# A change to a kernel

A Trainium2 kernel in Tile for eight cores. Each change is traced through the code before it is run; then its result is given, and at the end why.

## The inputs

From the reference program:

~~~python
kernel_name = 'mk_seq_postln_d1_jaxref_r8_0e9e3f'
~~~

The reference program's inputs, by name, type and shape, before any split over the cores:

~~~text
L0_attn_x: bfloat16 [4, 1024, 256]
L0_attn_Wq: bfloat16 [256, 2048]
L0_attn_Wk: bfloat16 [256, 512]
L0_attn_Wv: bfloat16 [256, 512]
L0_attn_Wo: bfloat16 [2048, 256]
L0_ffn_gate_w: bfloat16 [8, 256]
L0_ffn_w_up: bfloat16 [704, 256]
L0_ffn_w_gate: bfloat16 [704, 256]
L0_ffn_w_down: bfloat16 [256, 704]
L0_ffn_up_A: bfloat16 [8, 16, 256]
L0_ffn_up_B: bfloat16 [8, 704, 16]
L0_ffn_gate_A: bfloat16 [8, 16, 256]
L0_ffn_gate_B: bfloat16 [8, 704, 16]
L0_ffn_down_A: bfloat16 [8, 16, 704]
L0_ffn_down_B: bfloat16 [8, 256, 16]
~~~

## The kernel

This version passes the check below.

~~~python
from contextlib import ExitStack
import ml_dtypes
import numpy as np
import concourse.bass as bass
import concourse.tile as tile
from concourse import mybir
BF = mybir.dt.bfloat16
F32 = mybir.dt.float32
U32 = mybir.dt.uint32
H16 = mybir.dt.float16
ACT = mybir.ActivationFunctionType
ALU = mybir.AluOpType
AX = mybir.AxisListType
EN = mybir.EngineType
SCALE = 1.0 / float(np.sqrt(128.0))
NEG = -1e30
EPS = 1e-5
def input_shard_spec():
    return {"L0_attn_x": (("core_a", "core_b"), None, None)}
def _masks():
    r = np.arange(128)[:, None] % 64
    j = np.arange(64)[None, :]
    cur = np.where(j <= r, 0.0, NEG)
    prev = np.where(j > r, 0.0, NEG)
    none = np.full((128, 64), NEG)
    even = np.concatenate([cur, prev], 1)
    odd = np.concatenate([prev, cur], 1)
    first = np.concatenate([cur, none], 1)
    norm = np.concatenate([even, even, odd, odd], 1)
    firsts = np.concatenate([np.concatenate([first, first, odd, odd], 1), norm], 0)
    return norm.astype(ml_dtypes.bfloat16), firsts.astype(ml_dtypes.bfloat16)
def kernel(tc, ins, outs):
    nc = tc.nc
    x = ins["L0_attn_x"][0]
    Wq, Wk, Wv, Wo = (ins["L0_attn_" + n] for n in ("Wq", "Wk", "Wv", "Wo"))
    g = lambda n: ins["L0_ffn_" + n]
    out = outs[0][:, :, :].flatten_outer_dims()
    pid = nc.partition_id()
    par = pid % 2
    norm, firsts = _masks()
    c_mask = nc.inline_tensor(norm, name="c_mask")
    c_first = nc.inline_tensor(firsts, name="c_first")
    c_ident = nc.inline_tensor(np.eye(128).astype(ml_dtypes.bfloat16), name="c_ident")
    c_ident2 = nc.inline_tensor(np.tile(np.eye(64), (2, 2)).astype(ml_dtypes.bfloat16), name="c_ident2")
    c_identh = nc.inline_tensor(np.eye(128).astype(np.float16), name="c_identh")
    c_identf = nc.inline_tensor(np.eye(128).astype(np.float32), name="c_identf")
    c_iota = nc.inline_tensor(np.tile((np.arange(128) // 16)[None, :], (128, 1)).astype(np.float16), name="c_iota")
    osel = np.zeros((8, 2, 8), np.float32)
    for p in range(8):
        osel[p, :, p ^ 1] = 1.0
    c_osel = nc.inline_tensor(osel.reshape(16, 8), name="c_osel")
    groups = [list(range(8))]
    with ExitStack() as es:
        P1 = es.enter_context(tc.tile_pool(name="p1", bufs=1))
        W = es.enter_context(tc.tile_pool(name="work", bufs=2))
        W3 = es.enter_context(tc.tile_pool(name="work3", bufs=3))
        PB = es.enter_context(tc.tile_pool(name="psb", bufs=2, space=bass.MemoryType.PSUM))
        PS = es.enter_context(tc.tile_pool(name="pss", bufs=4, space=bass.MemoryType.PSUM))
        def big():
            return PB.tile([128, 1024], F32, name="big", tag="big")
        def small(dt=F32):
            return PS.tile([128, 512 if dt == F32 else 1024], dt, name="small" + str(dt)[-4:], tag="small")
        es.enter_context(tc.manual_schedule(engines={EN.PE, EN.Activation, EN.DVE, EN.Pool}))
        xs = P1.tile([128, 5, 256], BF, name="xs")
        ident = P1.tile([128, 128], BF, name="ident")
        ident2 = P1.tile([128, 128], BF, name="ident2")
        wk = P1.tile([128, 2, 512], BF, name="wk")
        wq = P1.tile([128, 2, 2048], BF, name="wq")
        wv = P1.tile([128, 2, 512], BF, name="wv")
        maskf = P1.tile([128, 512], BF, name="maskf")
        mask = P1.tile([128, 512], BF, name="mask")
        identh = P1.tile([128, 128], H16, name="identh")
        warm = P1.tile([128, 512], BF, name="warm")
        nc.vector.memset(warm[:], 0.0)
        tiny = P1.tile([128, 1], F32, name="tiny")
        nc.vector.memset(tiny[:], 0.0)
        Wr = lambda w: w.rearrange("(c p) n -> p c n", p=128)
        nc.sync.dma_start(out=xs[:, 0, :], in_=x[384:512, :])
        nc.scalar.dma_start(out=ident[:], in_=c_ident[:, :])
        nc.sync.dma_start(out=xs[:, 1:5, :], in_=x[bass.ds(par * 512, 512), :].rearrange("(t p) d -> p t d", p=128))
        nc.scalar.dma_start(out=wk[:], in_=Wr(Wk[:, :]))
        nc.scalar.dma_start(out=wq[:, :, 0:512], in_=Wr(Wq[:, 0:512]))
        nc.scalar.activation(out=tiny[:], in_=tiny[:], func=ACT.Exp)
        nc.sync.dma_start(out=maskf[:], in_=c_first[bass.ds(par * 128, 128), :])
        nc.sync.dma_start(out=ident2[:], in_=c_ident2[:, :])
        nc.sync.dma_start(out=wq[:, :, 512:1024], in_=Wr(Wq[:, 512:1024]))
        nc.sync.dma_start(out=wv[:], in_=Wr(Wv[:, :]))
        nc.sync.dma_start(out=mask[:], in_=c_mask[:, :])
        nc.sync.dma_start(out=wq[:, :, 1024:1536], in_=Wr(Wq[:, 1024:1536]))
        nc.sync.dma_start(out=identh[:], in_=c_identh[:, :])
        nc.sync.dma_start(out=wq[:, :, 1536:2048], in_=Wr(Wq[:, 1536:2048]))
        ubs = P1.tile([64, 8, 11, 16], BF, name="ubs")
        gbs = P1.tile([64, 8, 11, 16], BF, name="gbs")
        for t, n in ((ubs, "up_B"), (gbs, "gate_B")):
            nc.sync.dma_start(out=t[:].rearrange("p e l r -> p e (l r)"),
                              in_=g(n).rearrange("e (p l) r -> p e (l r)", l=11))
        dbs = P1.tile([64, 8, 4, 16], BF, name="dbs")
        nc.sync.dma_start(out=dbs[:].rearrange("p e l r -> p e (l r)"),
                          in_=g("down_B").rearrange("e (p l) r -> p e (l r)", l=4))
        wo = P1.tile([128, 16, 256], BF, name="wo")
        nc.sync.dma_start(out=wo[:], in_=Wo[:, :].rearrange("(h p) n -> p h n", p=128))
        gws = P1.tile([8, 256], BF, name="gws")
        nc.sync.dma_start(out=gws[:], in_=g("gate_w")[:, :])
        wds = P1.tile([128, 3, 64], BF, name="wds")
        nc.sync.dma_start(out=wds[:, 0:2, :], in_=g("w_down")[:, 640:704].rearrange("(c p) h -> p c h", p=128))
        nc.sync.dma_start(out=wds[:, 2, :], in_=g("down_A").rearrange("e r h -> (e r) h")[:, 640:704])
        identf = P1.tile([128, 128], F32, name="identf")
        nc.sync.dma_start(out=identf[:], in_=c_identf[:, :])
        iota = P1.tile([128, 128], H16, name="iota")
        nc.sync.dma_start(out=iota[:], in_=c_iota[:, :])
        oselt = P1.tile([2, 8], F32, name="oselt")
        nc.sync.dma_start(out=oselt[:], in_=c_osel[bass.ds(pid * 2, 2), :])
        mhalf = P1.tile([128, 4], F32, name="mhalf")
        nc.gpsimd.memset(mhalf[:], -0.5)
        eb9 = P1.tile([2, 1], F32, name="eb9")
        nc.gpsimd.memset(eb9[:], float(np.e))
        def evac(e, o, i):
            if e == "a":
                nc.scalar.copy(out=o, in_=i)
            else:
                nc.vector.tensor_copy(out=o, in_=i)
        mm = nc.tensor.matmul
        wps = big()
        for _ in range(8):
            mm(wps[:, 0:512], warm[:, 0:128], warm[:], start=True, stop=True, skip_group_check=True)
        xT = P1.tile([128, 2, 640], BF, name="xT")
        for c in range(2):
            ps = small(BF)
            for t in range(5):
                nc.tensor.transpose(ps[:, t * 128:(t + 1) * 128], xs[:, t, c * 128:(c + 1) * 128], ident[:])
            evac("av"[c], xT[:, c, :], ps[:, 0:640])
        kT = P1.tile([128, 4, 832], H16, name="kT")
        vA = P1.tile([128, 4, 512], H16, name="vA")
        vB = P1.tile([128, 4, 512], H16, name="vB")
        qT = P1.tile([128, 4, 8, 4, 64], H16, name="qT")
        def kproj(h):
            def f(e):
                ps = small()
                for c in range(2):
                    mm(ps[:], wk[:, c, h * 128:(h + 1) * 128], xT[:, c, 128:640], start=c == 0, stop=c == 1)
                pv = ps[:].rearrange("p (m a j) -> p m a j", m=4, a=2)
                evac("a", kT[:, h, 0:256].rearrange("p (m j) -> p m j", m=4), pv[:, :, 0, :])
                evac("v", kT[:, h, 320:576].rearrange("p (m j) -> p m j", m=4), pv[:, :, 1, :])
            return f
        def khalo(e):
            ps = small()
            for h in range(4):
                for c in range(2):
                    mm(ps[:, h * 64:(h + 1) * 64], wk[:, c, h * 128:(h + 1) * 128], xT[:, c, 64:128],
                       start=c == 0, stop=c == 1)
            evac(e, kT[:, :, 256:320], ps[:, 0:256].rearrange("p (h j) -> p h j", h=4))
        def kpair(h, n):
            if n % 2 == 0:
                o, st = (n // 2) * 64, 256
            else:
                o, st = ((n - 1) // 2) * 64, 320
            return kT[:, h, o:o + 2 * st].rearrange("p (a b) -> p a b", a=2)[:, :, 0:64]
        def vproj(m):
            def f(e):
                ps = small()
                for c in range(2):
                    mm(ps[:], xT[:, c, (m + 1) * 128:(m + 2) * 128], wv[:, c, :], start=c == 0, stop=c == 1)
                if m >= 0:
                    evac(e, vA[:, m, :], ps[:])
                    nc.gpsimd.tensor_copy(out=vB[0:64, m, :], in_=vA[0:64, m, :])
                    if m < 3:
                        nc.gpsimd.tensor_copy(out=vB[64:128, m + 1, :], in_=vA[64:128, m, :])
                else:
                    evac(e, vB[64:128, 0, :], ps[64:128, :])
            return f
        def qproj(h, r):
            def f(e):
                hq = h * 4 + r
                ps = small()
                for c in range(2):
                    mm(ps[:], wq[:, c, hq * 128:(hq + 1) * 128], xT[:, c, 128:640], start=c == 0, stop=c == 1)
                o, i = qT[:, h, :, r, :], ps[:].rearrange("p (n j) -> p n j", n=8)
                if e == "a":
                    nc.scalar.mul(out=o, in_=i, mul=SCALE)
                else:
                    nc.vector.tensor_scalar(out=o, in0=i, scalar1=SCALE, scalar2=None, op0=ALU.mult)
            return f
        wuT = P1.tile([128, 2, 704], BF, name="wuT")
        wgT = P1.tile([128, 2, 704], BF, name="wgT")
        wdT = P1.tile([128, 6, 256], BF, name="wdT")
        daT = P1.tile([128, 6, 128], BF, name="daT")
        ubT = P1.tile([128, 704], BF, name="ubT")
        gbT = P1.tile([128, 704], BF, name="gbT")
        dbT = P1.tile([128, 256], BF, name="dbT")
        aaT = P1.tile([128, 2, 2, 128], BF, name="aaT")
        gwT = P1.tile([128, 2, 8], BF, name="gwT")
        nc.sync.dma_start_transpose(out=wuT[:], in_=g("w_up")[:, :])
        nc.sync.dma_start_transpose(out=wgT[:], in_=g("w_gate")[:, :])
        for i, n in enumerate(("up_A", "gate_A")):
            nc.sync.dma_start_transpose(out=aaT[:, i, :, :], in_=g(n).rearrange("e r h -> (e r) h"))
        nc.sync.dma_start_transpose(out=wdT[:, 0:5, :], in_=g("w_down")[:, 0:640])
        nc.sync.dma_start_transpose(out=daT[:, 0:5, :], in_=g("down_A").rearrange("e r h -> (e r) h")[:, 0:640])
        def prep_d(e):
            ps = small(BF)
            for o in (0, 64):
                for c in range(3):
                    nc.tensor.transpose(ps[o:o + 64, c * 128:(c + 1) * 128], wds[:, c, :], ident[:])
            evac(e, wdT[:, 5, :], ps[:, 0:256])
            evac(e, daT[:, 5, :], ps[:, 256:384])
        srs = {}
        def prep_b0(s, d, L):
            sr = P1.tile([64, L, 8, 16], BF, name="sr" + d.name)
            nc.gpsimd.tensor_copy(out=sr[:].rearrange("p l e r -> p e l r"), in_=s[:])
            srs[d.name] = sr
        def prep_b(d, L):
            def f(e):
                sr = srs[d.name]
                ps = small(BF)
                for l in range(L):
                    nc.tensor.transpose(ps[:, l * 64:(l + 1) * 64], sr[:, l, :, :].rearrange("p e r -> p (e r)"), ident[0:64, 0:64])
                evac(e, d[:].rearrange("p (q l) -> p q l", l=L), ps[:, 0:L * 64].rearrange("p (l q) -> p q l", l=L))
            return f
        def prep_g(e):
            ps = small(BF)
            for c in range(2):
                nc.tensor.transpose(ps[:, c * 8:(c + 1) * 8], gws[:, c * 128:(c + 1) * 128], ident[0:8, 0:8])
            evac(e, gwT[:], ps[:, 0:16].rearrange("p (c e) -> p c e", c=2))
        aT = P1.tile([128, 16, 512], H16, name="aT")
        units = [(hf, h) for hf in range(2) for h in range(4)]
        St, Nm, Ex, Sm, Pn_, PT_, O_ = ({} for _ in range(7))
        def att_s(u):
            hf, h = units[u]
            S = St[u] = big()
            for b in range(2):
                mk = maskf if (hf == 0 and b == 0) else mask
                hb = slice(b * 64, (b + 1) * 64)
                mm(S[:, b * 512:(b + 1) * 512], ident2[hb, :], mk[hb, :], start=True, stop=True, skip_group_check=True)
            for t in range(8):
                n, rp = hf * 4 + t // 2, t % 2
                mm(S[:, t * 128:(t + 1) * 128].rearrange("p (a b) -> p a b", a=2),
                   qT[:, h, n, rp * 2:rp * 2 + 2, :].rearrange("p a b -> p (a b)"),
                   kpair(h, n), start=False, stop=True, skip_group_check=True)
        def att_r(u):
            nm = Nm[u] = W3.tile([128, 8], F32, name="nm")
            nc.vector.tensor_reduce(out=nm[:], in_=St[u][:].rearrange("p (t k) -> p t k", t=8), axis=AX.X, op=ALU.max, negate=True)
        def att_x(u, a, b):
            if a == 0:
                Ex[u] = W3.tile([128, 8, 128], H16, name="Pt")
                Sm[u] = W3.tile([128, 8], F32, name="sm")
            for t in range(a, b):
                nc.scalar.activation(out=Ex[u][:, t, :], in_=St[u][:, t * 128:(t + 1) * 128], func=ACT.Exp,
                                     bias=Nm[u][:, t:t + 1], scale=1.0, accum_out=Sm[u][:, t:t + 1])
        def att_n(u, split=8):
            rc = W3.tile([128, 8], F32, name="rc")
            Pn = Pn_[u] = W3.tile([128, 8, 128], H16, name="Pn")
            nc.vector.reciprocal(out=rc[:], in_=Sm[u][:])
            for eng, ts in ((nc.gpsimd, slice(8 - split, 8)), (nc.vector, slice(0, 8 - split))):
                w = ts.stop - ts.start
                if w:
                    eng.tensor_tensor(out=Pn[:, ts, :], in0=Ex[u][:, ts, :],
                                      in1=rc[:, ts].unsqueeze(2).to_broadcast([128, w, 128]), op=ALU.mult)
        def att_t(u):
            pp = PT_[u] = small(H16)
            for t in range(8):
                nc.tensor.transpose(pp[:, t * 128:(t + 1) * 128], Pn_[u][:, t, :], identh[:])
        def att_e(u):
            pp = PT_[u]
            PT = PT_[u] = W3.tile([128, 4, 256], H16, name="PT")
            nc.vector.tensor_copy(out=PT[:].rearrange("p a b -> p (a b)"), in_=pp[:])
        def att_v(u):
            hf, h = units[u]
            O_[u] = [small() for _ in range(2)]
            for b in range(2):
                for i in range(2):
                    n = hf * 4 + b * 2 + i
                    v = vA[:, (n - 1) // 2, :] if n % 2 else vB[:, n // 2, :]
                    mm(O_[u][b][:, i * 256:(i + 1) * 256], v[:, h * 128:(h + 1) * 128], PT_[u][:, b * 2 + i, :], start=True, stop=True)
        def att_g(u, es_="av"):
            hf, h = units[u]
            for b in range(2):
                n0 = hf * 4 + b * 2
                evac(es_[b], aT[:, h * 4:(h + 1) * 4, n0 * 64:(n0 + 2) * 64].rearrange("p r (n j) -> p n r j", n=2),
                     O_[u][b][:].rearrange("p (n r j) -> p n r j", n=2, r=4))
        yh = P1.tile([128, 4, 256], H16, name="yh")
        yT = P1.tile([128, 2, 512], H16, name="yT")
        mT = P1.tile([128, 2, 512], H16, name="mT")
        md = P1.tile([128, 512], H16, name="md")
        m8 = P1.tile([128, 4, 8], F32, name="m8")
        lmx = P1.tile([2, 2], F32, name="lmx")
        both = P1.tile([2, 2, 2], F32, name="both")
        ones2 = P1.tile([2, 128], F32, name="ones2")
        nc.vector.memset(ones2[:], 1.0)
        ones1 = P1.tile([128, 1], F32, name="ones1")
        nc.vector.memset(ones1[:], 1.0)
        eb8 = P1.tile([128, 8], F32, name="eb8")
        nc.gpsimd.memset(eb8[:], float(np.e))
        eP = P1.tile([128, 4, 2], F32, name="eP")
        z = P1.tile([128, 2, 2, 512], BF, name="z")
        st = {}
        def ln_s(tag, r):
            n = r.shape[1]
            bs = W.tile([128, n, 6], F32, name="bs" + tag)
            for t in range(n):
                nc.vector.bn_stats(out=bs[:, t, :], in_=r[:, t, :])
            return bs
        def ln_t(tag, bs):
            n = bs.shape[1]
            ag = W.tile([128, n, 2], F32, name="ag" + tag)
            for t in range(n):
                nc.vector.bn_aggr(out=ag[:, t, :], in_=bs[:, t, :])
            ve = W.tile([128, n], F32, name="ve" + tag)
            nc.vector.tensor_scalar(out=ve[:], in0=ag[:, :, 1], scalar1=EPS, scalar2=None, op0=ALU.add)
            rs = W.tile([128, n], F32, name="rs" + tag)
            nc.gpsimd.tensor_tensor(out=rs[:], in0=ve[:], in1=mhalf[:, 0:n], op=ALU.pow)
            return ag, rs
        def ln_b(r, ag, rs, o, t):
            nc.vector.tensor_scalar(out=o, in0=r[:, t, :], scalar1=ag[:, t, 0:1], scalar2=rs[:, t:t + 1],
                                    op0=ALU.subtract, op1=ALU.mult)
        def wo_p(p, a, b):
            if a == 0:
                st["wo", p] = small()
            ps = st["wo", p]
            for hq in range(a, b):
                for t in range(2):
                    ts = slice((p * 2 + t) * 128, (p * 2 + t + 1) * 128)
                    mm(ps[:, t * 256:(t + 1) * 256], aT[:, hq, ts], wo[:, hq, :], start=hq == 0 and t == 0, stop=hq == 15,
                       skip_group_check=True)
        def post_a(p):
            r = W.tile([128, 2, 256], F32, name="r1")
            nc.vector.tensor_tensor(out=r[:], in0=st["wo", p][:].rearrange("p (t d) -> p t d", t=2),
                                    in1=xs[:, p * 2 + 1:p * 2 + 3, :], op=ALU.add)
            st["ln", p] = r
        def post_a1(p):
            st["bs", p] = ln_s("1", st["ln", p])
        def post_a2(p):
            st["ln", p] = (st["ln", p], *ln_t("1", st["bs", p]))
        def post_b(p):
            for t in range(2):
                ln_b(*st["ln", p], yh[:, p * 2 + t, :], t)
        def post_c(p):
            ps = small(H16)
            for t in range(2):
                for c in range(2):
                    nc.tensor.transpose(ps[:, c * 256 + t * 128:c * 256 + (t + 1) * 128], yh[:, p * 2 + t, c * 128:(c + 1) * 128], identh[:])
            nc.scalar.copy(out=yT[:, :, p * 256:(p + 1) * 256], in_=ps[:, 0:512].rearrange("p (c j) -> p c j", c=2))
        def post_d0(p):
            ps = st["lg", p] = small()
            for t in range(2):
                ts = slice((p * 2 + t) * 128, (p * 2 + t + 1) * 128)
                for c in range(2):
                    mm(ps[:, t * 8:(t + 1) * 8], yT[:, c, ts], gwT[:, c, :], start=c == 0, stop=c == 1)
        def post_d(p):
            ps = st["lg", p]
            i8 = W.tile([128, 2, 8], U32, name="i8")
            lg = ps[:, 0:16].rearrange("p (t e) -> p t e", t=2)
            for t in range(2):
                nc.vector.max(out=m8[:, p * 2 + t, :], in_=lg[:, t, :])
            for t in range(2):
                nc.vector.max_index(out=i8[:, t, :], in_max=m8[:, p * 2 + t, :], in_values=lg[:, t, :])
            idf = W.tile([128, 2, 2], F32, name="idf")
            nc.vector.tensor_copy(out=idf[:], in_=i8[:, :, 0:2])
            oh = W.tile([128, 4, 128], H16, name="oh")
            for t in range(2):
                for k in range(2):
                    nc.vector.tensor_scalar(out=oh[:, k * 2 + t, :], in0=iota[:], scalar1=idf[:, t, k:k + 1], scalar2=2.0,
                                            op0=ALU.is_equal, op1=ALU.mult)
            st["oh", p] = oh
        def post_e(p):
            oh = st["oh", p]
            hs = slice(p * 256, (p + 1) * 256)
            sm = small()
            ps, pt = sm[:, 0:256].bitcast(H16), sm[:, 256:512]
            for i in range(4):
                nc.tensor.transpose(ps[:, i * 128:(i + 1) * 128], oh[:, i, :], identh[:])
            for t in range(2):
                nc.tensor.transpose(pt[0:2, t * 128:(t + 1) * 128], m8[:, p * 2 + t, 0:2], identf[:])
            nc.scalar.copy(out=mT[:, :, hs], in_=ps[:, 0:512].rearrange("p (k j) -> p k j", k=2))
            nc.vector.tensor_tensor(out=md[:, hs], in0=mT[:, 1, hs], in1=mT[:, 0, hs], op=ALU.subtract)
            st["pt", p] = pt
        def post_m(p):
            nc.vector.tensor_reduce(out=lmx[:, p:p + 1], in_=st["pt", p][0:2, 0:256], axis=AX.X, op=ALU.max)
        def post_z0(p):
            hs = slice(p * 256, (p + 1) * 256)
            ps = st["z", p] = small()
            for i in range(2):
                for c in range(2):
                    mm(ps[:, i * 256:(i + 1) * 256], aaT[:, i, c, :], yT[:, c, hs], start=c == 0, stop=c == 1)
        def post_z(p):
            hs = slice(p * 256, (p + 1) * 256)
            pv = st["z", p][:].rearrange("p (i j) -> p i j", i=2)
            for k, m in enumerate((mT[:, 0, hs], md[:, hs])):
                nc.vector.tensor_tensor(out=z[:, :, k, hs], in0=pv, in1=m.unsqueeze(1).to_broadcast([128, 2, 256]), op=ALU.mult)
        hT = P1.tile([128, 2, 2, 5, 256], BF, name="hT")
        hl = P1.tile([128, 2, 256], BF, name="hl")
        cP = P1.tile([128, 4, 2], F32, name="cP")
        ug = {}
        def up0(p, g, part=(0, 1)):
            hs = slice(p * 256, (p + 1) * 256)
            if 0 in part:
                if g < 2:
                    t = big()
                    ug[p, g] = (t[:, 0:512], t[:, 512:1024])
                else:
                    ug[p, g] = (small()[:, :], small()[:, :])
            for i in part:
                o, wT = ug[p, g][i], (wuT, wgT)[i]
                for jj in range(2):
                    j = g * 2 + jj
                    oo = o[:, jj * 256:(jj + 1) * 256]
                    for c in range(2):
                        if j < 5:
                            mm(oo, wT[:, c, j * 128:(j + 1) * 128], yT[:, c, hs], start=c == 0 and jj == 0, stop=c == 1, skip_group_check=True)
                        else:
                            for k in range(2):
                                mm(oo[k * 64:(k + 1) * 64, :], wT[:, c, 640:704], yT[:, c, hs], start=False, stop=c == 1, skip_group_check=True)
        def up0z(p, g):
            hs = slice(p * 256, (p + 1) * 256)
            for i, bT in enumerate((ubT, gbT)):
                o = ug[p, g][i]
                for jj in range(2):
                    j = g * 2 + jj
                    oo = o[:, jj * 256:(jj + 1) * 256]
                    if j < 5:
                        mm(oo, bT[:, j * 128:(j + 1) * 128], z[:, i, 0, hs], start=False, stop=True, skip_group_check=True)
                    else:
                        for k in range(2):
                            mm(oo[k * 64:(k + 1) * 64, :], bT[:, 640:704], z[:, i, 0, hs], start=False, stop=True, skip_group_check=True)
                        mm(oo[64:128, :], bT[:, 640:704], z[:, i, 1, hs], start=False, stop=True, skip_group_check=True)
        def up1(p, g):
            hs = slice(p * 256, (p + 1) * 256)
            for i, bT in enumerate((ubT, gbT)):
                for jj in range(2 if g < 2 else 1):
                    j = g * 2 + jj
                    mm(ug[p, g][i][:, jj * 256:(jj + 1) * 256], bT[:, j * 128:(j + 1) * 128], z[:, i, 1, hs],
                       start=False, stop=True, skip_group_check=True)
        def act(p, g, k):
            u, gg = ug[p, g]
            n = 256 if (g == 2 and k == 1) else 512
            su = W3.tile([128, 512], BF, name="su")
            nc.scalar.activation(out=su[:, 0:n], in_=u[:, 0:n], func=ACT.Silu)
            if g < 2:
                nc.vector.tensor_tensor(out=hT[:, p, k, g * 2:g * 2 + 2, :].rearrange("p a b -> p (a b)"), in0=gg, in1=su[:], op=ALU.mult)
            else:
                nc.vector.tensor_tensor(out=hT[:, p, k, 4, :], in0=gg[:, 0:256], in1=su[:, 0:256], op=ALU.mult)
                if k == 0:
                    nc.vector.tensor_tensor(out=hl[:, p, :], in0=gg[:, 256:512], in1=su[:, 256:512], op=ALU.mult)
        zk = P1.tile([128, 2, 2, 256], BF, name="zk")
        def down_a(p):
            hs = slice(p * 256, (p + 1) * 256)
            da = [small() for _ in range(2)]
            for k in range(2):
                for j in range(5):
                    mm(da[k][:, 0:256], daT[:, j, :], hT[:, p, k, j, :], start=j == 0, stop=False)
            for k in range(2):
                mm(da[k][:, 0:256], daT[k * 64:(k + 1) * 64, 5, :], hl[k * 64:(k + 1) * 64, p, :], start=False, stop=True)
            for k in range(2):
                nc.vector.tensor_tensor(out=zk[:, p, k, :], in0=da[k][:, 0:256], in1=mT[:, k, hs], op=ALU.mult)
        def down_b(p, t):
            ps = st["dn", p, t] = [small() for _ in range(2)]
            ts = slice(t * 128, (t + 1) * 128)
            for k in range(2):
                for j in range(5):
                    mm(ps[k][:, 0:256], hT[:, p, k, j, ts], wdT[:, j, :], start=j == 0, stop=False)
            for k in range(2):
                mm(ps[k][:, 0:256], hl[k * 64:(k + 1) * 64, p, ts], wdT[k * 64:(k + 1) * 64, 5, :], start=False, stop=False)
            for k in range(2):
                mm(ps[k][:, 0:256], zk[:, p, k, ts], dbT[:], start=False, stop=True)
        def down_c(p, t):
            ps = st["dn", p, t]
            tt = p * 2 + t
            r = W.tile([128, 1, 256], F32, name="r2")
            nc.vector.scalar_tensor_tensor(out=r[:, 0, :], in0=ps[1][:, 0:256], scalar=cP[:, tt, 1:2], in1=yh[:, tt, :], op0=ALU.mult, op1=ALU.add)
            nc.vector.scalar_tensor_tensor(out=r[:, 0, :], in0=ps[0][:, 0:256], scalar=cP[:, tt, 0:1], in1=r[:, 0, :], op0=ALU.mult, op1=ALU.add)
            st["l2", p, t] = (r, *ln_t("2", ln_s("2", r)))
        kproj(0)("a")
        khalo("v")
        for r in range(4):
            qproj(0, r)("av"[r % 2])
        att_s(0)
        att_r(0)
        kproj(1)("a")
        att_x(0, 0, 2)
        qproj(1, 0)("v")
        qproj(1, 1)("a")
        att_x(0, 2, 5)
        qproj(1, 2)("v")
        qproj(1, 3)("v")
        fill = [vproj(-1), vproj(0), vproj(1), kproj(2)] + [qproj(2, r) for r in range(4)]
        fill += [vproj(2), vproj(3), kproj(3)] + [qproj(3, r) for r in range(4)]
        fill += [prep_g, prep_b(ubT, 11), prep_b(gbT, 11), prep_b(dbT, 4), prep_d]
        def nf(e):
            if fill:
                fill.pop(0)(e)
        for i in range(8):
            if i > 1:
                att_t(i - 2)
            if i > 0:
                att_n(i - 1, {1: 2, 6: 4}.get(i, 8))
            if i > 1:
                att_e(i - 2)
            if i < 7:
                att_s(i + 1)
                att_r(i + 1)
            att_x(i, 5 if i == 0 else 0, 8 if i == 0 else 3)
            if i < 2:
                nf("v")
                nf("a")
            if i == 6:
                post_a(0)
                post_a1(0)
            if i == 7:
                post_a2(0)
            if i > 0:
                att_x(i, 3, 8)
            if i > 1:
                att_v(i - 2)
            if i == 7:
                post_b(0)
                post_c(0)
            if i > 1:
                att_g(i - 2, "aa" if i > 5 else "av")
            if i == 4:
                wo_p(0, 0, 8)
            if i == 5:
                wo_p(0, 8, 12)
                wo_p(0, 12, 16)
            if i == 7:
                wo_p(1, 0, 4)
                post_d0(0)
            if i < 2:
                nf("v")
                nf("a")
                nf("v")
                nf("a")
                nf("v")
                if i == 0:
                    nf("a")
            else:
                nf("v")
            if i == 2:
                prep_b0(ubs, ubT, 11)
            if i == 3:
                prep_b0(gbs, gbT, 11)
                prep_b0(dbs, dbT, 4)
        att_t(6)
        att_n(7, 4)
        att_e(6)
        nc.scalar.activation(out=tiny[:], in_=tiny[:], func=ACT.Silu)
        post_d(0)
        post_z0(0)
        wo_p(1, 4, 8)
        att_v(6)
        att_g(6, "aa")
        att_t(7)
        att_e(7)
        post_e(0)
        up0(0, 0, (0,))
        att_v(7)
        att_g(7, "aa")
        post_z(0)
        post_m(0)
        wo_p(1, 8, 12)
        up0(0, 0, (1,))
        up0z(0, 0)
        wo_p(1, 12, 16)
        post_a(1)
        post_a1(1)
        post_a2(1)
        act(0, 0, 0)
        up0(0, 1)
        up0z(0, 1)
        post_b(1)
        post_c(1)
        act(0, 1, 0)
        up1(0, 0)
        up0(0, 2, (0,))
        post_d0(1)
        post_d(1)
        act(0, 0, 1)
        up0(0, 2, (1,))
        post_z0(1)
        up1(0, 1)
        post_e(1)
        act(0, 1, 1)
        up0z(0, 2)
        post_z(1)
        act(0, 2, 0)
        post_m(1)
        up0(1, 0)
        up1(0, 2)
        act(0, 2, 1)
        def bcast2(v, o):
            dg = W.tile([2, 2], F32, name="dg")
            nc.vector.tensor_scalar(out=dg[:], in0=identf[0:2, 0:2], scalar1=v, scalar2=None, op0=ALU.mult)
            mm(o, ones2[:], dg[:], start=True, stop=True)
        nc.vector.tensor_tensor(out=both[:, 0, 0:1], in0=lmx[:, 0:1], in1=lmx[:, 1:2], op=ALU.max)
        ps = small()
        bcast2(both[:, 0, 0:1], ps[:, 0:2])
        up0z(1, 0)
        dP = P1.tile([128, 4, 2], F32, name="dP")
        nc.vector.tensor_tensor(out=dP[:], in0=m8[:, :, 0:2], in1=ps[:, 0:2].unsqueeze(1).to_broadcast([128, 4, 2]), op=ALU.subtract)
        nc.gpsimd.tensor_tensor(out=eP[:].rearrange("p t k -> p (t k)"), in0=eb8[:], in1=dP[:].rearrange("p t k -> p (t k)"), op=ALU.pow)
        act(1, 0, 0)
        up0(1, 1)
        up0z(1, 1)
        ps = small()
        for t in range(4):
            mm(ps[0:2, 0:1], eP[:, t, :], ones1[:], start=t == 0, stop=t == 3)
        nc.vector.tensor_copy(out=both[:, 0, 1:2], in_=ps[0:2, 0:1])
        every = P1.tile([2, 8, 2], F32, name="every")
        with tc.collective(replica_groups=groups, shared_outs=[every[:]], sems=1) as cc:
            (recv,) = cc.sems
            cc.remote_dma_broadcast_einops(every[:], both[:, 0, :], remote_sem=recv, repeat="R p f -> S p R f")
            act(1, 1, 0)
            down_a(0)
            up1(1, 0)
            act(1, 0, 1)
            up0(1, 2)
            up0z(1, 2)
            act(1, 2, 0)
            up1(1, 1)
            act(1, 1, 1)
            cc.wait_inc(recv, 16, acquire=[every[:]])
        ot = P1.tile([2, 2, 8], F32, name="ot")
        nc.vector.tensor_tensor(out=ot[:], in0=every[:].rearrange("p r f -> p f r"), in1=oselt[:].unsqueeze(1).to_broadcast([2, 2, 8]), op=ALU.mult)
        nc.vector.tensor_reduce(out=both[:, 1, :], in_=ot[:], axis=AX.X, op=ALU.add)
        dm = P1.tile([2, 1], F32, name="dm")
        nc.vector.tensor_scalar(out=dm[:], in0=both[:, 1, 0:1], scalar1=both[:, 0, 0:1], scalar2=80.0, op0=ALU.subtract, op1=ALU.min)
        fe = P1.tile([2, 1], F32, name="fe")
        nc.gpsimd.tensor_tensor(out=fe[:], in0=eb9[:], in1=dm[:], op=ALU.pow)
        up1(1, 2)
        act(1, 2, 1)
        tot = P1.tile([2, 1], F32, name="tot")
        nc.vector.scalar_tensor_tensor(out=tot[:], in0=both[:, 1, 1:2], scalar=fe[:], in1=both[:, 0, 1:2], op0=ALU.mult, op1=ALU.add)
        cf = P1.tile([2, 1], F32, name="cf")
        nc.vector.reciprocal(out=cf[:], in_=tot[:])
        mine = [P1.tile([128, 256], BF, name="mine%d" % t) for t in range(4)]
        allo = [P1.tile([128, 8, 256], BF, name="allo%d" % t) for t in range(4)]
        with tc.collective(replica_groups=groups, shared_outs=[a[:] for a in allo], sems=4) as cc:
            def send(p, t):
                tt = p * 2 + t
                ln_b(*st["l2", p, t], mine[tt][:], 0)
                cc.remote_dma_broadcast_einops(allo[tt][:], mine[tt][:], remote_sem=cc.sems[tt], repeat="R p f -> S p R f")
            down_b(0, 0)
            ps = small()
            bcast2(cf[:], ps[:, 0:2])
            nc.vector.tensor_tensor(out=cP[:], in0=eP[:], in1=ps[:, 0:2].unsqueeze(1).to_broadcast([128, 4, 2]), op=ALU.mult)
            down_c(0, 0)
            down_b(0, 1)
            down_c(0, 1)
            send(0, 0)
            down_a(1)
            send(0, 1)
            down_b(1, 0)
            down_c(1, 0)
            down_b(1, 1)
            down_c(1, 1)
            send(1, 0)
            send(1, 1)
            for tt in range(4):
                cc.wait_inc(cc.sems[tt], 16, acquire=[allo[tt][:]])
                nc.sync.dma_start(out=out[:, :].rearrange("(r t p) d -> t p r d", r=8, t=4)[tt], in_=allo[tt][:])
~~~

## The check

Each version is built for the chip and then run in the instruction-level simulator with its race detector on. The run must end, and the outputs must be finite and agree with the reference within bounds. A version can fail by a data race, a semaphore race, a deadlock, NaN or inf, wrong values, a read of memory that it has not written, or a refusal by the build. The simulator fills memory that was never written with NaN and refuses most reads of bytes that still belong to an earlier tile. Tile gives a tile its slot at its first write; tiles of one tag take their slots in the order in which the code first writes them, while other ready work may be reordered; a deadlock over slots is found when the kernel is built.

## Change 1, to the kernel above

~~~diff
--- before.py
+++ after.py
@@ -489,8 +489,10 @@
         for i in range(8):
             if i > 1:
                 att_t(i - 2)
+            if i == 7:
+                post_a2(0)
             if i > 0:
-                att_n(i - 1, {1: 2, 6: 4}.get(i, 8))
+                att_n(i - 1, {1: 2, 6: 4, 7: 4}.get(i, 8))
             if i > 1:
                 att_e(i - 2)
             if i < 7:
@@ -503,25 +505,16 @@
             if i == 6:
                 post_a(0)
                 post_a1(0)
-            if i == 7:
-                post_a2(0)
             if i > 0:
                 att_x(i, 3, 8)
             if i > 1:
                 att_v(i - 2)
-            if i == 7:
-                post_b(0)
-                post_c(0)
-            if i > 1:
                 att_g(i - 2, "aa" if i > 5 else "av")
             if i == 4:
                 wo_p(0, 0, 8)
             if i == 5:
                 wo_p(0, 8, 12)
                 wo_p(0, 12, 16)
-            if i == 7:
-                wo_p(1, 0, 4)
-                post_d0(0)
             if i < 2:
                 nf("v")
                 nf("a")
@@ -537,30 +530,36 @@
             if i == 3:
                 prep_b0(gbs, gbT, 11)
                 prep_b0(dbs, dbT, 4)
+        while fill:
+            nf("a")
+        post_b(0)
         att_t(6)
         att_n(7, 4)
         att_e(6)
-        nc.scalar.activation(out=tiny[:], in_=tiny[:], func=ACT.Silu)
-        post_d(0)
-        post_z0(0)
-        wo_p(1, 4, 8)
+        wo_p(1, 0, 4)
+        post_c(0)
         att_v(6)
         att_g(6, "aa")
         att_t(7)
         att_e(7)
-        post_e(0)
-        up0(0, 0, (0,))
+        post_d0(0)
+        post_d(0)
+        wo_p(1, 4, 8)
         att_v(7)
         att_g(7, "aa")
+        post_z0(0)
+        up0(0, 0, (0,))
+        post_e(0)
+        nc.scalar.activation(out=tiny[:], in_=tiny[:], func=ACT.Silu)
+        wo_p(1, 8, 12)
         post_z(0)
-        post_m(0)
-        wo_p(1, 8, 12)
-        up0(0, 0, (1,))
-        up0z(0, 0)
         wo_p(1, 12, 16)
         post_a(1)
         post_a1(1)
         post_a2(1)
+        post_m(0)
+        up0(0, 0, (1,))
+        up0z(0, 0)
         act(0, 0, 0)
         up0(0, 1)
         up0z(0, 1)
@@ -576,28 +575,33 @@
         post_z0(1)
         up1(0, 1)
         post_e(1)
+        post_z(1)
         act(0, 1, 1)
         up0z(0, 2)
-        post_z(1)
         act(0, 2, 0)
+        up0(1, 0)
+        up0z(1, 0)
         post_m(1)
-        up0(1, 0)
-        up1(0, 2)
-        act(0, 2, 1)
         def bcast2(v, o):
             dg = W.tile([2, 2], F32, name="dg")
             nc.vector.tensor_scalar(out=dg[:], in0=identf[0:2, 0:2], scalar1=v, scalar2=None, op0=ALU.mult)
             mm(o, ones2[:], dg[:], start=True, stop=True)
         nc.vector.tensor_tensor(out=both[:, 0, 0:1], in0=lmx[:, 0:1], in1=lmx[:, 1:2], op=ALU.max)
+        up1(0, 2)
+        act(0, 2, 1)
         ps = small()
         bcast2(both[:, 0, 0:1], ps[:, 0:2])
-        up0z(1, 0)
+        act(1, 0, 0)
+        up0(1, 1)
+        up0z(1, 1)
         dP = P1.tile([128, 4, 2], F32, name="dP")
         nc.vector.tensor_tensor(out=dP[:], in0=m8[:, :, 0:2], in1=ps[:, 0:2].unsqueeze(1).to_broadcast([128, 4, 2]), op=ALU.subtract)
         nc.gpsimd.tensor_tensor(out=eP[:].rearrange("p t k -> p (t k)"), in0=eb8[:], in1=dP[:].rearrange("p t k -> p (t k)"), op=ALU.pow)
-        act(1, 0, 0)
-        up0(1, 1)
-        up0z(1, 1)
+        act(1, 1, 0)
+        up1(1, 0)
+        act(1, 0, 1)
+        up0(1, 2)
+        up0z(1, 2)
         ps = small()
         for t in range(4):
             mm(ps[0:2, 0:1], eP[:, t, :], ones1[:], start=t == 0, stop=t == 3)
@@ -606,15 +610,12 @@
         with tc.collective(replica_groups=groups, shared_outs=[every[:]], sems=1) as cc:
             (recv,) = cc.sems
             cc.remote_dma_broadcast_einops(every[:], both[:, 0, :], remote_sem=recv, repeat="R p f -> S p R f")
-            act(1, 1, 0)
-            down_a(0)
-            up1(1, 0)
-            act(1, 0, 1)
-            up0(1, 2)
-            up0z(1, 2)
             act(1, 2, 0)
             up1(1, 1)
             act(1, 1, 1)
+            up1(1, 2)
+            act(1, 2, 1)
+            down_a(0)
             cc.wait_inc(recv, 16, acquire=[every[:]])
         ot = P1.tile([2, 2, 8], F32, name="ot")
         nc.vector.tensor_tensor(out=ot[:], in0=every[:].rearrange("p r f -> p f r"), in1=oselt[:].unsqueeze(1).to_broadcast([2, 2, 8]), op=ALU.mult)
@@ -623,8 +624,6 @@
         nc.vector.tensor_scalar(out=dm[:], in0=both[:, 1, 0:1], scalar1=both[:, 0, 0:1], scalar2=80.0, op0=ALU.subtract, op1=ALU.min)
         fe = P1.tile([2, 1], F32, name="fe")
         nc.gpsimd.tensor_tensor(out=fe[:], in0=eb9[:], in1=dm[:], op=ALU.pow)
-        up1(1, 2)
-        act(1, 2, 1)
         tot = P1.tile([2, 1], F32, name="tot")
         nc.vector.scalar_tensor_tensor(out=tot[:], in0=both[:, 1, 1:2], scalar=fe[:], in1=both[:, 0, 1:2], op0=ALU.mult, op1=ALU.add)
         cf = P1.tile([2, 1], F32, name="cf")
~~~

### Trace

1. Hunks in order.
 - Loop head: `post_a2(0)` moves ahead of `att_n(6)` at i=7, and the split for i=7 goes from 8 to 4 (Pool/DVE shares of `Pn`).
 - Loop body: `post_b(0)`, `post_c(0)`, `wo_p(1, 0, 4)` and `post_d0(0)` leave i=7; `att_v` and `att_g` now share one `if i > 1`.
 - After the loop: `while fill`, then the p=0 chain re-ordered (tags small and big, `tiny`, `yT`, `mT`, `z`).
 - p=1 start: `post_z(1)` earlier, `up0z(1, 0)` beside `up0(1, 0)`, `up1(0, 2)`/`act(0, 2, 1)` after the max.
 - Before the first collective: `act(1, 0, 0)` up to `up0z(1, 2)` ahead of the `eP` sum.
 - Inside the collective: `up1(1, 2)`, `act(1, 2, 1)` enter and `down_a(0)` goes last. No shape, pool size or semaphore count changes.

2. Fill list. Its length is 4+4+3+4+5 = 20. i=0 pops 2+6 = 8, i=1 pops 2+5 = 7, and i=2..6 pop one each, giving 20. At i=3 `prep_b(ubT, 11)` follows the `prep_b0` of i=2; at i=4 and i=5 the gbT and dbT forms follow those of i=3. `while fill` runs zero times.

3. `att_n(6, 4)` at i=7. Pool takes `slice(4, 8)` and DVE `slice(0, 4)`; together they cover all eight. Could `Ex[6]` or `Sm[6]` be incomplete? `att_x(6, 0, 3)` and `att_x(6, 3, 8)` were both issued at i=6. Both operands are SBUF, so Pool's half reads no PSUM.

4. `post_a2(0)` at i=7 reads `st["bs", 0]`, written by `post_a1(0)` at i=6. Its Pool `pow` now precedes Pool's half of `att_n(6)`; the inputs are `ve` from DVE and `mhalf`, neither depending on that half. `post_b(0)` then reads `ag` and `rs` after the loop, and `post_c(0)` comes after `post_b(0)`.

5. aT readers. `wo_p(1, a, b)` reads columns 256:512, which come from units 4..7. Heads 0-3 need `att_g(4)` (i=6). Heads 4-7 need `att_g(5)` (i=7, before the loop ends). `wo_p(1, 8, 12)` follows `att_g(6, "aa")`, and `wo_p(1, 12, 16)` follows `att_g(7, "aa")`. Every head is written before it is read.

6. Slots of tag small: four, one bank each. Can PE need a fifth while the freeing read stands later? Entering the tail, `wo0` was freed by `post_a(0)` at i=6 and the attention tiles of unit 5 by `att_g(5)`: zero live.
 - `att_t(6)` 1, `att_e(6)` 0.
 - `wo_p(1, 0, 4)` 1, held on.
 - `post_c(0)` 2, back to 1.
 - `att_v(6)` 3, `att_g` 1. `att_t(7)` 2, `att_e(7)` 1.
 - `post_d0(0)` 2, `post_d(0)` 1.
 - `att_v(7)` 3, `att_g` 1.
 - `post_z0(0)` 2, `post_e(0)` 3.
 - `post_z(0)` 2, `post_a(1)` 1, `post_m(0)` 0.
 Peak three.

7. Same tag, next stretch. `post_c(1)` goes 1 then 0. `up0(0, 2, (0,))` first-writes u: 1. `post_d0(1)` 2, `post_d(1)` 1. `up0(0, 2, (1,))` 2. `post_z0(1)` 3. `post_e(1)` 4, exactly full. The next first write of this tag is the `bcast2` tile. Before it stand `post_z(1)` (3), `post_m(1)` (2), and `act(0, 2, 0)` with `act(0, 2, 1)` (0). The bcast tile makes 1 and the `dP` subtract frees it. `up0(1, 2)` makes 2, the `eP` sum 3, and its copy to `both` returns it to 2. `act(1, 2, 1)` then gives 0 and `down_a(0)` 2, freed by the `zk` multiplies. No fifth tile is ever needed.

8. Does a long-held tile such as `wo1` block a ring order? Tiles are drawn from a pool of free slots, and `wo0` was held from i=4 to i=6 across more than four later tiles in unchanged lines. A strict ring would already stick there, so live count is the measure.

9. Tag big: two slots. `up0(0, 0, (0,))` needs a score tile freed; all of `att_x(7)` lies in the loop. `up0(0, 1)` takes the other. `up0(1, 0)` needs `ug[0, 0]` done: `act(0, 0, 1)` is earlier. `up0(1, 1)` needs `ug[0, 1]` done: `act(0, 1, 1)` is earlier. Closed.

10. Accumulation values. k=0 must be read before k=1 is added. For p=1: `up0z(1, 0)`, `act(1, 0, 0)`, `up1(1, 0)`, `act(1, 0, 1)`; `up0z(1, 1)`, `act(1, 1, 0)`, `up1(1, 1)`, `act(1, 1, 1)`; `up0z(1, 2)`, `act(1, 2, 0)`, `up1(1, 2)`, `act(1, 2, 1)`. For p=0 g=2: `up0z`, `act(0, 2, 0)`, `up1(0, 2)`, `act(0, 2, 1)`. All in the right order, and reader and adder share a tile, so the dependence is tracked.

11. has_written bits. The Trainium skill's PSUM page says a start clears the bits of the whole bank over the quadrants written. The split `up0(0, 0, (0,))` and `(1,)` use columns 0:512 and 512:1024, two different banks. In each, only c=0, jj=0 starts; the second half overwrites because its bits are clear. `wo_p` starts only at `hq == 0 and t == 0`, and its bank is its own throughout the longer interleave. The start of another tile cannot reach it.

12. z and mask reads. `post_z(0)` follows `post_e(0)` (`mT`, `md`) and `post_z0(0)`; `up0z(0, 0)` follows `post_z(0)`. `post_z(1)` follows `post_e(1)`, and `up0z(1, 0)` follows `post_z(1)`. `post_e(0)` reads `oh` from `post_d(0)`, which is earlier. The `pt` part of the `post_e(0)` tile is read by `post_m(0)` before the tile is released.

13. Max and exchange. `lmx[:, 0:1]` and `lmx[:, 1:2]` are written by `post_m(0)` and `post_m(1)`, both before the max. `both[:, 0, 1:2]` is written from the `eP` sum before the broadcast reads `both[:, 0, :]`. `both[:, 1, :]` is written after the `wait_inc` and lies outside the sent slice. The wait on `recv` still asks 16 and still acquires `every`; the moved compute touches neither.

14. Remaining consumers. `down_a(0)` needs `hT[:, 0]` and `hl[:, 0]`: g=0, 1, 2 for both k are complete before the collective. `down_a(1)` and `down_b(1, t)` need `act(1, 2, 1)`, now even earlier. `su` has three slots, each read by DVE right after ACT writes it. `oh`, `r1` and `dg` have two slots for two uses.

15. Cross-engine cycle? Each of PE, ACT, DVE and Pool follows code order, and every read found above has its producer earlier in that order, as has every slot release. A common order with only backward edges cannot cycle. The `tiny` Silu reads a tile written at the start. It moves only the table switch, and no Exp follows it.

16. Weighing. Apart from the new split of `att_n(6)` between Pool and DVE, the change is a permutation, and the arithmetic is the same. The riskiest access is the `post_e(1)` tile, which fills the fourth small slot; it closes because `post_z(1)`, `post_m(1)` and `act(0, 2, 1)` all precede the next small tile in `bcast2`. No fault was found, so the forecast is a pass.

Verdict before the run: it passes the check (chance of passing: 92 in 100).

### Result

The version passed the check.

## Why change 1 passed

A near version deadlocked:

~~~text
concourse.bass_interp.DeadlockException: Deadlock detected!
Tile smallat32_994 (needed by I-995, InstMatmult from kernel.py::369) is waiting for a slot of tag 'small' of pool 'pss' (bufs=4); all of that tag's slots are held by smallat32_872, smallat32_951, smallat32_952, smallat32_985.
If the tiles on a line above must be live at the same time, raise bufs= for their tag or give some of them another tag.
Core 0, ins I-996, InstMatmult from kernel.py::369 deadlocked waiting for instruction I-995, InstMatmult from kernel.py::369 to start in instruction I-996
[cut]
~~~

From that version to this one:

~~~diff
--- before.py
+++ after.py
@@ -558,4 +558,5 @@
         post_a1(1)
         post_a2(1)
+        post_m(0)
         up0(0, 0, (1,))
         up0z(0, 0)
@@ -581,5 +582,4 @@
         up0(1, 0)
         up0z(1, 0)
-        post_m(0)
         post_m(1)
         def bcast2(v, o):
~~~

The riskiest place is the first write of the `post_e(1)` tile, because tag `small` has `bufs=4`. When it is written, three such tiles are live: the two `small()` of `up0(0, 2, ...)` and the tile of `post_z0(1)`. The tile of `post_e(0)` would be the fourth, but `post_m(0)` stands before `up0(0, 0, (1,))` and makes the last read of its `pt` part. So `post_e(1)` takes the fourth slot.

In the near version `post_m(0)` stood after `up0z(1, 0)`, later than `post_e(1)`. The message then shows smallat32_994 waiting while 872, 951, 952 and 985 hold all four slots. By creation order these are likely the tiles of `post_e(0)`, the `up0(0, 2, ...)` pair and `post_z0(1)`; the message does not name the functions.

None of the four could be freed first. `post_z(1)` needs `mT` and `md` from `post_e(1)`, and `post_m(0)`, `act(0, 2, 0)` and `act(0, 2, 1)` stand later under `manual_schedule`. The deciding rule, that a tile keeps its slot until its last reader, is borne out by the message. The starting kernel was protected by its `post_m(0)` right after `post_z(0)`.

On a chip. No chip run of this version is shown, and a pass in the simulator leaves that open.

The trace in hindsight. Steps 6 and 7 decided it: step 6 ends with `post_m(0)` bringing the live count to 0, and step 7 then counts `post_e(1)` as "4, exactly full". The recount agrees: two tiles of `up0(0, 2, ...)`, one of `post_z0(1)`, one of `post_e(1)`. Step 6's peak of three and step 2's 20 fills also hold.

Step 16 names the right tile but credits only the releases after it; the release by `post_m(0)`, which leaves the slot free for it, is counted in step 6 and not weighed in step 16.

Step 8 inferred from unchanged lines that slots are not a strict ring; the list of holders, 872 beside 985, agrees with that. The pass settles the slot doubts, since a deadlock over slots is found when the kernel is built.

To carry over. When reordering a kernel with manually scheduled engines, count the live tiles of each PSUM tag at every first write, and check that the last reader of each older tile is issued before the write that needs its slot.
